# A change to a kernel

A Trainium2 kernel in raw Bass. Each change is traced through the code before it is run; then its result is given, and at the end why.

## The inputs

From the reference program:

~~~python
kernel_name = 'mk_conv_preact_d4_conv_nhwc32_r2_df3bb2'
~~~

The reference program's inputs, by name, type and shape:

~~~text
x: float32 [32, 32, 32, 32]
L0_conv_weight: float32 [1, 32, 32, 32, 32, 9]
L0_conv_bias_p: float32 [1, 32, 32, 32]
L0_conv_gamma: float32 [32]
L0_conv_beta: float32 [32]
L1_conv_weights: float32 [32, 32, 32, 32, 3, 3]
L2_conv_weight: float32 [1, 32, 32, 32, 32, 9]
L2_conv_bias_p: float32 [1, 32, 32, 32]
L2_conv_gamma: float32 [32]
L2_conv_beta: float32 [32]
L3_conv_weight: float32 [32, 32, 560, 32]
L3_conv_idx_a: int32 [496]
L3_conv_idx_b: int32 [496]
~~~

## The kernel

This version passes the check below. Parts that the changes do not touch are left out, as marked.

~~~python
from contextlib import ExitStack
import concourse.bass as bass
from concourse import mybir
F32 = mybir.dt.float32
F16 = mybir.dt.float16
BF16 = mybir.dt.bfloat16
I32 = mybir.dt.int32
ALU = mybir.AluOpType
ACT = mybir.ActivationFunctionType
X = mybir.AxisListType.X
P = 128
B = C = H = W = 32
G = 4
V = 32 // G
TAPS = 3
STATE = V * W * B
BLOCK = W * B
BLOCKS = 8
PIECES = 4
COLS = W // PIECES
CHUNKS = BLOCKS * PIECES
KINDS = 3
REACH = TAPS * C
CHUNK = KINDS * COLS * REACH
PIECE = COLS * B
ABS_DVE = 2048
SLOTS = 8
FIRST_SLOT = (0, 0, 4)
FRONT = 8
XSLOTS = 4
GN_COUNT = C * H * 2
BN_COUNT = B * H * W
GN_EPS = 1e-5
BN_EPS = 1e-5
HALF_SCALE = 1024.0
MASKS = 2
PAIRS = W * (W - 1) // 2
FEATS = 2 * W + PAIRS
PT = 4
TILED = PT * P
SQUARES = TILED - PAIRS
C4 = 4
NK = V * C // C4
POS = G * C4
FCOL = POS * B
PART = C * B
KPART = C // C4
GROUP = 4
NGROUP = NK // GROUP
WSLOTS = 4
WSTEP = PT * POS * W
HALF = GROUP // 2
GT = GROUP * PT
GCOLS = GROUP * C4 * B
OWN = HALF * C4 * W
ASLOTS = 2
BSLOTS = 4
FSLOTS = 8
LSLOTS = 3
TILES = NK * PT
PILED = 5
def build(nc, x, w_conv, bias, gamma_beta, w_pairs, w_own, mats, sel_rows, sel_index, split, out):
    ctx = ExitStack()
    with ctx:
        def sb(name, shape, dt):
            return ctx.enter_context(nc.sbuf_tensor(name, shape, dt))
        def sem(name):
            return ctx.enter_context(nc.semaphore(name))
        def sems(name, n):
            return [sem(f"{name}{i}") for i in range(n)]
        state_a = sb("state_a", [P, STATE + BLOCK], F32)
        state_b = sb("state_b", [P, STATE + BLOCK], F32)
# ... lines 73 to 85 left out
        MB = BLOCKS * B
# ... lines 87 to 98 left out
        rest = as_f32[:, CHUNK:CHUNK + PIECES * PIECE].rearrange("p (j n) -> p j n", j=PIECES)
        sq_row = as_f32[:, 3 * CHUNK // 2:3 * CHUNK // 2 + BLOCK].rearrange("p (h n) -> p h n", h=2)
        sq_out = stats[:, 0, :]
        sel_i = as_f32[:, 0:TILED].bitcast(I32)
        flat = wring.rearrange("p s n -> p (s n)")
        first = SLOTS // 2 * CHUNK
        wpairs = flat[:, first:first + WSLOTS * WSTEP].rearrange("p (s n) -> p s n", s=WSLOTS)
        own_w = flat[:, 0:4 * OWN].rearrange("p (h k n) -> p h k n", h=2, k=2)
        own_x, own_xsq = (flat[:, 4 * OWN + k * GCOLS:4 * OWN + (k + 1) * GCOLS] for k in range(2))
        first = 4 * OWN + 2 * GCOLS
        parts = flat[:, first:first + 4 * PART].bitcast(F16).rearrange("p (s g n) -> p s g n", s=2, g=G)
        flat16 = signs.rearrange("p s n -> p (s n)")
        hi_lo = flat16[:, 0:4 * PART].rearrange("p (s k n) -> p s k n", s=2, k=2)
        ring = flat16[:, 4 * PART:4 * PART + GROUP * FCOL].rearrange("p (s n) -> p s n", s=GROUP)
        feats = state_b[:, 0:FSLOTS * FCOL].rearrange("p (s n) -> p s n", s=FSLOTS)
        left = state_b[:, FSLOTS * FCOL:(FSLOTS + LSLOTS) * FCOL].rearrange("p (s n) -> p s n", s=LSLOTS)
        BESIDE = (FSLOTS + LSLOTS) * FCOL
        xn = state_b[:, BESIDE:BESIDE + 2 * PART].rearrange("p (s n) -> p s n", s=2)
        psum = ctx.enter_context(nc.psum_tensor("psum", [P, 8, 512], F32))
# ... lines 118 to 137 left out
        squares = sems("squares", 4)
        gn_red = sems("gn_red", 4)
        piled = sem("piled")
# ... lines 141 to 165 left out
        lo_split = sem("lo_split")
        squared = sem("squared")
        split_out = sems("split_out", V)
        parts_in = sems("parts_in", V)
        ring_made = sem("ring_made")
        pairs_in = sems("pairs_in", WSLOTS)
        own_in = sems("own_in", 2)
        own_copied = sem("own_copied")
        own_used = sem("own_used")
        gathered = sem("gathered")
        left_made = sem("left_made")
        feats_made = sem("feats_made")
        mixed = sem("mixed")
        result_made = sem("result_made")
        out_sem = sem("out_sem")
        block = ctx.enter_context(nc.Block())
        states = [(state_a, state_b), (state_a, state_b), (state_b, state_a)]
        def blk(t, m):
            return t[:, m * BLOCK:(m + 1) * BLOCK]
        def rows_of(t, e):
            return t[:, e * 512:(e + 1) * 512]
        def normed(layer, m, j):
            aux = states[layer][1]
            first = (m + 1) * BLOCK + j * PIECE
            return aux[:, first:first + PIECE]
        def at(e):
            return (e % 2, e // 2) if e < FRONT else divmod(e, PIECES)
        def order(m, j):
            return 2 * j + m if m < 2 else PIECES * m + j
        def needed(n):
            m, j = divmod(n, PIECES)
            return order(min(m + 1, BLOCKS - 1), j)
        def slot(layer, n):
            return (n + FIRST_SLOT[layer]) % (PIECES if layer == 1 else SLOTS)
        def loads(layer, n):
            if layer == 0:
                return n // SLOTS + 1
            if layer == 1:
                return CHUNKS // SLOTS + n // PIECES + 1
            early = CHUNKS // SLOTS + (CHUNKS // PIECES if slot(2, n) < PIECES else 0)
            return early + n // SLOTS + 1
        def wait_normed(eng, layer, e):
            if layer == 1 and e < FRONT:
                eng.wait_ge(front_made, FRONT + e + 1)
            else:
                eng.wait_ge(norm_made[layer], e + 1 - (FRONT if layer == 1 else 0))
        def normalise(eng, layer, e):
            m, j = at(e)
# ... lines 214 to 224 left out
        def halves(layer, e):
            m, j = at(e)
            return normed(layer, m, j).bitcast(F16).rearrange("p (k n) -> p k n", k=2)
        @block.sync
        def _(sp):
            def load_weights(layer, n):
                s = slot(layer, n)
                sp.dma_start(wring[:, s, :], w_conv[layer][n]).then_inc(w_in[s], 16)
            def load_pairs(k):
                sp.dma_start(wpairs[:, k % WSLOTS, :], w_pairs[k]).then_inc(pairs_in[k % WSLOTS], 16)
            def load_own(grp, half):
                sp.dma_start(own_w[:, half, :, :], w_own[grp, half]).then_inc(own_in[half], 16)
            def signed(n):
                sp.wait_ge(signs_made, n + 1)
                sp.wait_ge(abs_made, n + 1)
            for m in range(BLOCKS):
                sp.dma_start(blk(state_a, m), blk(x, m)).then_inc(x_in[m], 16)
            sp.dma_start(mats_sb[:, :, :], mats).then_inc(mats_in, 16)
            for n in range(CHUNKS):
                if n >= SLOTS:
                    signed(n - SLOTS)
                load_weights(0, n)
            for n in range(CHUNKS):
                if n < PIECES:
                    signed(CHUNKS - SLOTS + n)
                else:
                    sp.wait_ge(conv_done, CHUNKS + n - PIECES + 1)
                load_weights(1, n)
                if n >= CHUNKS // 2 and n % PIECES == 0:
# ... lines 254 to 256 left out
            for n in range(PIECES, CHUNKS):
                if n < SLOTS:
                    sp.wait_ge(conv_done, 2 * CHUNKS - SLOTS + n + 1)
                else:
                    signed(CHUNKS + n - SLOTS)
                load_weights(2, n)
            signed(2 * CHUNKS - PIECES - 1)
            for k in range(WSLOTS):
                load_pairs(k)
            signed(2 * CHUNKS - 1)
            for half in range(2):
                load_own(0, half)
            def put_split(i):
                sp.wait_ge(hi_split, i + 1)
                sp.wait_ge(lo_split, i + 1)
                sp.dma_start(split[i].rearrange("k p n -> p k n"), hi_lo[:, i % 2, :, :]).then_inc(split_out[i], 16)
            def get_parts(i):
                sp.wait_ge(split_out[i], 16)
                if i >= 2:
                    sp.wait_ge(ring_made, (i - 1) * KPART)
                for side in range(2):
                    for k in range(2):
                        first = (2 * side + k) * W
                        sp.dma_start(parts[first:first + W, i % 2, :, :],
                                     split[i, k].rearrange("(g w) n -> w g n", g=G)).then_inc(parts_in[i], 16)
            for i in range(2):
                put_split(i)
                get_parts(i)
            for k in range(NK):
                sp.wait_ge(mixed, PT * (k + 1))
                if k + WSLOTS < NK:
                    load_pairs(k + WSLOTS)
                grp, half = k // GROUP, k % GROUP // HALF
                if k % HALF == 0 and grp + 1 < NGROUP:
                    sp.wait_ge(own_used, 2 * grp + half + 1)
                    load_own(grp + 1, half)
                if k % (2 * GROUP) == 2 * GROUP - 1 and (grp + 3) // 2 < V:
                    put_split((grp + 3) // 2)
                if k % (2 * GROUP) == 0 and 2 <= grp // 2 + 1 < V:
                    get_parts(grp // 2 + 1)
                if k % HALF == 1 and k > HALF:
                    done = k // HALF
                    sp.wait_ge(result_made, 2 + done)
                    cols = slice((done - 1) * HALF * C4 * B, done * HALF * C4 * B)
                    sp.dma_start(out[:, cols], state_a[:, cols]).then_inc(out_sem, 16)
            sp.wait_ge(result_made, 2 + 2 * NGROUP)
            cols = slice((2 * NGROUP - 1) * HALF * C4 * B, 2 * NGROUP * HALF * C4 * B)
            sp.dma_start(out[:, cols], state_a[:, cols]).then_inc(out_sem, 16)
            sp.wait_ge(out_sem, 16 * 2 * NGROUP)
        @block.gpsimd
        def _(pool):
            for dst, src in [(sel_i, sel_index), (row_id[:, :], sel_rows), (gb_sb[:, :], gamma_beta),
                             (bias_sb[0][:, :], bias[0]), (bias_sb[1][:, :], bias[1])]:
                pool.dma_start(dst, src).then_inc(consts_in, 16)
            pool.memset(nothing, 0.0).then_inc(nothing_set, 1)
            centre = [0]
            def xn_of(layer, e, made):
                if layer != 1:
                    pool.wait_ge(norm_made[layer], e - XSLOTS + 1)
                sub, mul = normalise(pool, layer, e)
                sub().then_inc(centred, 1)
                centre[0] += 1
                pool.wait_ge(centred, centre[0])
                mul().then_inc(made, 1)
            def low_half(layer, e):
                pool.wait_ge(hi_made, CHUNKS * (layer // 2) + e + 1)
                hv = halves(layer, e)
                pool.tensor_tensor(hv[:, 1, :], xn_ring[:, e % XSLOTS, :], hv[:, 0, :], ALU.subtract).then_inc(norm_made[layer], 1)
            def copy_near(layer, n):
                m, j = divmod(n, PIECES)
                wait_normed(pool, layer, order(m, j))
                if n >= PIECES:
                    pool.wait_ge(conv_done, CHUNKS * layer + n - PIECES + 1)
                dst, src = near[:, j, :], normed(layer, m, j)
                if layer != 1:
                    dst, src = dst.bitcast(F16), src.bitcast(F16)
                pool.tensor_copy(dst, src).then_inc(near_made, 1)
            for layer in range(3):
                pool.wait_ge(gn_ready[layer], 1)
                ready = 0
                for n in range(CHUNKS):
# ... lines 338 to 342 left out
                            low_half(layer, e - 1)
                        if layer != 1 and e == CHUNKS - 1:
                            low_half(layer, e)
                    ready = max(ready, upto)
                    copy_near(layer, n)
            def copy_ring(k):
                if k % (2 * GROUP) == 0:
                    pool.wait_ge(parts_in[k // GROUP // 2], 16 * 2 * 2)
                if k >= GROUP:
                    pool.wait_ge(gathered, (k - GROUP + 1) * PT)
                pool.tensor_copy(ring[:, k % GROUP, :].rearrange("p (g n) -> p g n", g=G),
                                 parts[:, k // KPART % 2, :, k % KPART * C4 * B:(k % KPART + 1) * C4 * B]).then_inc(ring_made, 1)
            def copy_own(grp):
                pool.wait_ge(part_made, grp // 2 + 1)
                if grp:
                    pool.wait_ge(own_used, 2 * grp)
                pool.tensor_copy(own_x, xn[:, grp // 2 % 2, grp % 2 * GCOLS:(grp % 2 + 1) * GCOLS]).then_inc(own_copied, 1)
            for i in range(1, PILED):
                pool.wait_ge(squares[3], i + 1)
                if i > 1:
                    pool.wait_ge(piled, i - 1)
                pool.tensor_tensor(blk(state_b, 0), blk(state_b, 0), blk(state_b, i), ALU.add).then_inc(piled, 1)
            m_op, r_op = (t[:, 0:B].unsqueeze(1).to_broadcast([P, C, B]) for t in (mean, rstd))
            def normalise_part(i):
                if i >= 2:
                    pool.wait_ge(squared, 2 * (i - 1))
                    pool.wait_ge(hi_split, i - 1)
                    pool.wait_ge(lo_split, i - 1)
                    pool.wait_ge(own_copied, 2 * (i - 1))
                dst, src = (t.rearrange("p (c b) -> p c b", b=B) for t in (xn[:, i % 2, :], state_a[:, i * PART:(i + 1) * PART]))
                pool.tensor_tensor(dst, src, m_op, ALU.subtract).then_inc(part_centred, 1)
                pool.wait_ge(part_centred, i)
                pool.tensor_tensor(dst, dst, r_op, ALU.mult).then_inc(part_made, 1)
            pool.wait_ge(part_made, 1)
            normalise_part(1)
            for grp in range(NGROUP):
                copy_ring(grp * GROUP)
                copy_ring(grp * GROUP + 1)
                copy_own(grp)
                if grp % 2 and grp // 2 + 2 < V:
                    normalise_part(grp // 2 + 2)
                copy_ring(grp * GROUP + 2)
                copy_ring(grp * GROUP + 3)
        CONSTS = 16 * 5
        @block.scalar
        def _(act):
            def take_root(out, inv, nth):
                act.wait_ge(inverse, nth)
                act.activation(out, inv, ACT.Sqrt).then_inc(root, 1)
            def square(layer):
                st, aux = states[layer]
                for m in range(BLOCKS):
                    if layer == 0:
                        act.wait_ge(x_in[m], 16)
                    else:
                        act.wait_ge(state_done[0], m + 1)
                    act.activation(blk(aux, m), blk(st, m), ACT.Square).then_inc(squares[layer], 1)
            def sign_of(layer, n):
                done = CHUNKS * (layer // 2) + n
                act.wait_ge(w_in[slot(layer, n)], 16 * loads(layer, n))
                if done:
                    act.wait_ge(signs_made, done)
                act.activation(unused[:, :], wring[:, slot(layer, n), ABS_DVE:], ACT.Abs, accum_out=abs_sums[:, CHUNKS + n:CHUNKS + n + 1])
                act.activation(signs[:, n % PIECES, :], wring[:, slot(layer, n), :], ACT.Sign).then_inc(signs_made, 1)
            def high_half(layer, e):
                if e < FRONT:
                    act.wait_ge(front_made, FRONT * layer + e + 1)
                else:
                    act.wait_ge(xn_made, (CHUNKS - FRONT) * (layer // 2) + e - FRONT + 1)
                act.activation(halves(layer, e)[:, 0, :], xn_ring[:, e % XSLOTS, :], ACT.Copy).then_inc(hi_made, 1)
            def load_beyond(layer, n):
                m, j = divmod(n, PIECES)
                wait_normed(act, layer, needed(n))
                for quad, other in ((0, m + 1), (G - 1, m - 1)):
                    q = slice(quad * C, (quad + 1) * C)
                    src = normed(layer, other, j)[q, :] if 0 <= other < BLOCKS else nothing[q, :]
                    act.dma_start(beyond[q, j, :], src).then_inc(beyond_in[j], 16)
            def used(layer, n):
                if n >= PIECES:
                    act.wait_ge(conv_done, CHUNKS * layer + n - PIECES + 1)
            def square_half(layer, e):
                m = layer // 2
                if e or m:
                    act.wait_ge(rows_squared, 2 * BLOCKS * m + e)
                act.wait_ge(bank_free[e % 2], 1 + BLOCKS * layer + e // 2 + 1)
                act.activation(sq_out, rows_of(states[layer][1], e), ACT.Square,
                               accum_out=square_sums[:, e:e + 1]).then_inc(rows_squared, 1)
            def square_row(e):
                act.wait_ge(bank_free[e % 2], 1 + BLOCKS + e // 2 + 1)
                if e >= 2:
                    act.wait_ge(row_summed, e - 1)
                act.activation(sq_row[:, e % 2, :], rows_of(state_b, e), ACT.Square).then_inc(row_squared, 1)
            act.wait_ge(nothing_set, 1)
            for layer in range(3):
# ... lines 437 to 483 left out
                for m in range(MASKS, BLOCKS):
                    act.wait_ge(relu_made[m2], m + 1)
                    act.activation(blk(scratch, m), blk(scratch, m), ACT.Sign).then_inc(masks_made[m2], 1)
            for i in range(V):
                act.wait_ge(transposed, i + 1)
                act.activation(blk(state_b, i), blk(state_a, i), ACT.Square).then_inc(squares[3], 1)
            take_root(rstd[:, 0:B], tmp_a[:, 0:B], 6)
            def high(i):
                act.wait_ge(part_made, i + 1)
                if i >= 2:
                    act.wait_ge(split_out[i - 2], 16)
                act.activation(hi_lo[:, i % 2, 0, :], xn[:, i % 2, :], ACT.Copy, scale=HALF_SCALE).then_inc(hi_split, 1)
            def square_own(grp):
                act.wait_ge(part_made, grp // 2 + 1)
                if grp:
                    act.wait_ge(own_used, 2 * grp)
                act.activation(own_xsq, xn[:, grp // 2 % 2, grp % 2 * GCOLS:(grp % 2 + 1) * GCOLS],
                               ACT.Square).then_inc(squared, 1)
            high(0)
            square_own(0)
            high(1)
            for n in range(TILES):
                grp, t = n // GT, n % GT
                if t == GT // 2 + 3 and grp + 1 < NGROUP:
                    square_own(grp + 1)
                if t == GT // 2 + 5 and grp % 2 and grp // 2 + 2 < V:
                    high(grp // 2 + 2)
                act.wait_ge(gathered, n + 1)
                if n >= LSLOTS:
                    act.wait_ge(feats_made, n - LSLOTS + 1)
                act.activation(left[:, n % LSLOTS, :], psum[:, n % ASLOTS, :], ACT.Copy,
                               scale=1.0 / HALF_SCALE / HALF_SCALE).then_inc(left_made, 1)
        @block.vector
        def _(dve):
            chain = [0]
            def link(ins):
                chain[0] += 1
                ins.then_inc(dve_chain, 1)
                dve.wait_ge(dve_chain, chain[0])
            def inverse_root(out, var, tmp, eps, nth):
                link(dve.tensor_scalar(var, var, eps, None, ALU.add))
                dve.reciprocal(tmp, var).then_inc(inverse, 1)
                dve.wait_ge(root, nth)
                link(dve.tensor_tensor(tmp, out, out, ALU.mult))
                link(dve.tensor_tensor(tmp, tmp, var, ALU.mult))
                link(dve.tensor_scalar(tmp, tmp, -0.5, 1.5, ALU.mult, ALU.add))
                link(dve.tensor_tensor(out, out, tmp, ALU.mult))
            dve.memset(sc[:, :], 0.0).then_inc(bank_free[0], 1)
            dve.memset(abs_sums[:, :], 0.0).then_inc(sums_cleared, 1)
            dve.memset(row_sums[:, 0:1], 0.0).then_inc(bank_free[1], 1)
            dve.memset(row_sums[:, 1:2], 0.0).then_inc(result_made, 2)
            dve.wait_ge(consts_in, CONSTS)
            dve.tensor_scalar(sel[:, :], sel_i, row_id[:, 0:1], None, ALU.is_equal).then_inc(sel_made, 1)
            def sum_rows(side, src, m, layer):
                dve.tensor_reduce(red[:, side, m * B:(m + 1) * B], blk(src, m).rearrange("p (h b) -> p b h", b=B), X,
                                  ALU.add).then_inc(gn_red[layer], 1)
            for layer in range(3):
                st, scratch = states[layer]
                if layer < 2:
                    for m in range(BLOCKS + 1):
# ... lines 544 to 546 left out
                        if m:
                            dve.wait_ge(squares[layer], m)
                            sum_rows(1, scratch, m - 1, layer)
                dve.wait_ge(gn_sums[layer], 1)
# ... lines 551 to 556 left out
                inverse_root(rs, tb, ta, GN_EPS, (1, 3, 4)[layer])
                dve.tensor_scalar(rs, rs, 1.0 if layer == 1 else HALF_SCALE, None, ALU.mult).then_inc(gn_ready[layer], 1)
                dve.wait_ge(gn_ready[layer], 1)
                for e in range(FRONT):
# ... lines 561 to 565 left out
                if layer == 1:
                    link(dve.memset(sums, 0.0))
                    link(dve.memset(sums_sq, 0.0))
                    for e in range(2 * BLOCKS):
# ... lines 570 to 572 left out
                        dve.transpose(rows_of(scratch, e).rearrange("p (w b) -> p w b", b=B),
                                      psum[:, h, :].rearrange("p (w o) -> p w o", o=C)).then_inc(bank_free[h], 1)
                        dve.wait_ge(bank_free[h], 1 + BLOCKS + m + 1)
                        link(dve.tensor_tensor(sums[:, cols], sums[:, cols], rows_of(scratch, e), ALU.add))
                        dve.wait_ge(row_squared, e + 1)
                        dve.tensor_tensor(sums_sq[:, cols], sums_sq[:, cols], sq_row[:, h, :], ALU.add).then_inc(row_summed, 1)
                        dve.wait_ge(row_summed, e + 1)
                    continue
# ... lines 581 to 585 left out
                def evacuate(e):
                    m, h = divmod(e, 2)
                    raw = rows_of(scratch, e).rearrange("p (w b) -> p w b", b=B)
                    dve.wait_ge(conv_done, CHUNKS * layer + PIECES * m + 3 + h)
                    dve.transpose(raw, psum[:, h, :].rearrange("p (w o) -> p w o", o=C)).then_inc(bank_free[h], 1)
                    dve.wait_ge(bank_free[h], 1 + BLOCKS * layer + m + 1)
                    dve.tensor_reduce(row_sums[:, e * 16:(e + 1) * 16], raw, X, ALU.add).then_inc(rows_summed, 1)
                for n in range(CHUNKS):
                    dve.wait_ge(w_in[slot(layer, n)], 16 * loads(layer, n))
                    if n == 0 and m2:
                        dve.wait_ge(abs_red[0], 1)
                    dve.tensor_reduce(abs_sums[:, n:n + 1], wring[:, slot(layer, n), 0:ABS_DVE],
                                      X, ALU.add, apply_absolute_value=True).then_inc(abs_made, 1)
                    if n % PIECES == 3:
                        evacuate(2 * (n // PIECES))
# ... lines 601 to 604 left out
                dve.wait_ge(signs_made, CHUNKS * (m2 + 1))
                dve.tensor_reduce(abs_sum[:, :], abs_sums[:, :], X, ALU.add).then_inc(abs_red[m2], 1)
                dve.wait_ge(rows_summed, 2 * BLOCKS * (m2 + 1))
                link(dve.tensor_tensor(bias_sq, row_sums[:, :], bias_sb[m2][:, :], ALU.mult))
# ... lines 609 to 618 left out
                dve.scalar_tensor_tensor(sc[:, 3:4], sc[:, 24:25], sc[:, 0:1], sc[:, 23:24], ALU.mult,
                                         ALU.add).then_inc(bn_sums_in[m2], 1)
                dve.wait_ge(bn_sums[m2], 1)
                link(dve.tensor_scalar(sc[:, 6:8], psum[:, 4, 8:10], 1.0 / BN_COUNT, None, ALU.mult))
# ... lines 623 to 631 left out
                for m in range(BLOCKS):
                    y = blk(scratch, m).rearrange("p (r b) -> p r b", b=B)
                    off = offset[:, m * W:(m + 1) * W].unsqueeze(2).to_broadcast([P, W, B])
                    dve.scalar_tensor_tensor(y, y, sc[:, 25:26], off, ALU.mult, ALU.add).then_inc(bn_affine[m2], 1)
                for m in range(MASKS):
                    dve.wait_ge(relu_made[m2], m + 1)
                    dve.tensor_scalar(blk(scratch, m), blk(scratch, m), 0.0, None, ALU.is_gt).then_inc(masked[m2], 1)
                dve.wait_ge(relu_made[m2], BLOCKS)
                dve.tensor_reduce(sc[:, 13:14], relu_sums[:, :], X, ALU.add).then_inc(relu_red[m2], 1)
# ... lines 641 to 665 left out
            def low(i):
                dve.wait_ge(part_made, i + 1)
                dve.wait_ge(hi_split, i + 1)
                dve.scalar_tensor_tensor(hi_lo[:, i % 2, 1, :], xn[:, i % 2, :], HALF_SCALE, hi_lo[:, i % 2, 0, :],
                                         ALU.mult, ALU.subtract).then_inc(lo_split, 1)
            def add_result(half):
                dve.wait_ge(mixed, (half + 1) * HALF * PT)
                cols = slice(half * HALF * C4 * B, (half + 1) * HALF * C4 * B)
                dve.tensor_tensor(state_a[:, cols], psum[:, 6 + half % 2, 0:HALF * C4 * B], state_a[:, cols], ALU.add
                                  ).then_inc(result_made, 1)
            low(0)
            low(1)
            for n in range(TILES):
# ... lines 679 to 681 left out
                if n % (HALF * PT) == 3 and n > HALF * PT:
                    add_result(n // (HALF * PT) - 1)
                dve.wait_ge(left_made, n + 1)
                if n >= FSLOTS:
                    dve.wait_ge(mixed, n - FSLOTS + 1)
# ... lines 687 to 690 left out
        def _(pe):
            def conv(layer, it, j, started):
# ... lines 693 to 725 left out
                if not binary:
                    views = rest.rearrange("p j (q h b) -> p j q h b", q=2, b=B)
                    for q in range(2):
                        for g in range(G):
                            col = (2 * j + q) * P
                            last = pe.matmul(psum[g * B:(g + 1) * B, col // 512, col % 512:col % 512 + P], views[:, j, q, g, :],
                                             identity, start=False, stop=False, skip_group_check=True)
                last.then_inc(conv_done, 1)
            pe.wait_ge(mats_in, 16)
            for layer in range(3):
# ... lines 736 to 749 left out
                else:
                    pe.wait_ge(row_summed, 2 * BLOCKS)
                    for side, total in enumerate((sums, sums_sq)):
                        by_t = total.rearrange("p (q t b) -> p q t b", t=2, b=B)
                        for t in range(2):
                            last = pe.matmul(psum[:, 4 + side, :], everywhere, by_t[:, :, t, :], start=(t == 0), stop=(t == 1))
                last.then_inc(gn_sums[layer], 1)
                with pe.Fori(0, BLOCKS) as it:
                    started = set()
# ... lines 759 to 763 left out
                pe.wait_ge(abs_red[m], 1)
                pe.matmul(psum[:, 4, 0:1], everywhere, abs_sum[:, :], start=True, stop=True).then_inc(abs_total[m], 1)
                pe.wait_ge(bn_sums_in[m], 1)
                pe.matmul(psum[:, 4, 8:10], same_channel, sc[:, 2:4], start=True, stop=True).then_inc(bn_sums[m], 1)
                pe.wait_ge(relu_red[m], 1)
                pe.matmul(psum[:, 4, 24:25], everywhere, sc[:, 13:14], start=True, stop=True).then_inc(relu_total[m], 1)
            def squares_of(i):
                for h in range(2):
                    last = pe.matmul(psum[:, 5, :], same_pair, state_b[:, (2 * i + h) * 512:(2 * i + h + 1) * 512],
                                     start=(i == PILED and h == 0), stop=(i == 0 and h == 1))
                return last
            for i in range(V):
# ... lines 776 to 779 left out
                if i == V - 1:
                    last.then_inc(gn_acc[3], 1)
                if i > PILED:
                    pe.wait_ge(squares[3], i)
                    squares_of(i - 1)
            pe.wait_ge(squares[3], V)
            squares_of(V - 1)
            pe.wait_ge(piled, PILED - 1)
            squares_of(0).then_inc(gn_sums[3], 1)
            pe.wait_ge(sel_made, 1)
            def gather(j, t):
                if t % PT == 0:
                    pe.wait_ge(ring_made, j * GROUP + (t // PT + 1))
                for side in range(2):
                    half = slice(side * 2 * W, (side + 1) * 2 * W)
                    bank = (0, ASLOTS)[side] + t % (ASLOTS, BSLOTS)[side]
                    last = pe.matmul(psum[:, bank, :], sel[half, t % PT * P:(t % PT + 1) * P],
                                     ring[half, t // PT, :], start=True, stop=True)
                last.then_inc(gathered, 1)
            def own_terms(half):
                for k in range(2):
                    for c in range(HALF * C4):
                        n = half * HALF * C4 + c
                        for g in range(G):
                            q = slice(g * W, (g + 1) * W)
                            last = pe.matmul(psum[q, 6 + half, c * B:(c + 1) * B], own_w[q, half, k, c * W:(c + 1) * W],
                                             (own_x, own_xsq)[k][q, n * B:(n + 1) * B],
                                             start=(k == 0 and c == 0), stop=False, skip_group_check=True)
                last.then_inc(own_used, 1)
            def mix(j, t):
                s = t // PT
                if t % PT == 0:
                    pe.wait_ge(pairs_in[s], j * 16 + 16)
                pe.wait_ge(feats_made, j * GT + (t + 1))
                wt = wpairs[:, s, :].rearrange("p (t c g o) -> p t c g o", t=PT, c=C4, g=G)
                f = feats[:, t % FSLOTS, :].rearrange("p (g c b) -> p g c b", g=G, c=C4)
                for c in range(C4):
                    for g in range(G):
                        col = (s % HALF * C4 + c) * B
                        last = pe.matmul(psum[g * W:(g + 1) * W, 6 + s // HALF, col:col + B], wt[:, t % PT, c, g, :],
                                         f[:, g, c, :], start=False, stop=(t % (HALF * PT) == HALF * PT - 1),
                                         skip_group_check=True)
                last.then_inc(mixed, 1)
            def group(j, ahead):
                for t in range(GT):
                    if t == 0:
                        pe.wait_ge(own_copied, j + 1)
                        pe.wait_ge(squared, j + 1)
                    if t % (GT // 2) == 0:
                        pe.wait_ge(own_in[t // (GT // 2)], j * 16 + 16)
                        pe.wait_ge(result_made, j * 2 + (t // (GT // 2) + 1))
                    for n in range(t + ASLOTS, t + 2 * ASLOTS) if t % ASLOTS == 0 else ():
                        if n < GT or ahead:
                            pe.wait_ge(left_made, j * GT + (n - ASLOTS + 1))
                            if n < GT:
                                gather(j, n)
                            else:
                                gather(j + 1, n - GT)
                    if t % (GT // 2) == 0:
                        own_terms(t // (GT // 2))
                    mix(j, t)
            for t in range(ASLOTS):
                gather(0, t)
            with nc.Fori(0, NGROUP - 1, engines=bass.OrderedEngineSet([pe.engine]), head_slot={pe.engine: 0}) as j:
                group(j, True)
            group(NGROUP - 1, False)
def _chunks(np, w):
    m, j, q = (np.arange(n) for n in (BLOCKS, PIECES, G))
    row = np.zeros((BLOCKS, KINDS, G), int)
    tap = np.zeros((KINDS, G), int)
    for kind, quad, out_row, k in ((0, 0, 1, 0), (0, 1, 1, 1), (0, 2, 1, 2), (0, 3, 0, 0),
                                   (1, 0, 3, 2), (1, 1, 2, 0), (1, 2, 2, 1), (1, 3, 2, 2),
                                   (2, 0, 0, 1), (2, 1, 0, 2), (2, 2, 3, 0), (2, 3, 3, 1)):
        row[:, kind, quad] = PIECES * m + out_row
        tap[kind, quad] = k
    col = np.arange(W)[:, None] + np.arange(TAPS) - 1
    col_tap = np.broadcast_to(TAPS - 1 - np.arange(TAPS), (W, TAPS)).copy()
    col[0, 0], col_tap[0, 0] = 0, 0
    col[W - 1, TAPS - 1], col_tap[W - 1, TAPS - 1] = W - 1, TAPS - 1
    w = w[row, np.broadcast_to(tap, row.shape)]
    w = w[:, :, :, col, col_tap]
    w = w.reshape(BLOCKS, KINDS, G, PIECES, COLS, TAPS, C, C)
    return w.transpose(0, 3, 2, 6, 1, 4, 5, 7).reshape(CHUNKS, P, CHUNK)
def _rearranged(np, inputs):
    x = inputs["x"]
    xs = x.reshape(B, C, H, V, G).transpose(4, 1, 3, 2, 0).reshape(P, STATE)
    w0 = inputs["L0_conv_weight"].reshape(C, C, H, W, TAPS, TAPS).transpose(3, 5, 2, 4, 1, 0)
    w1 = inputs["L1_conv_weights"].transpose(0, 5, 1, 4, 3, 2)
    w2 = inputs["L2_conv_weight"].reshape(C, C, H, W, TAPS, TAPS).transpose(2, 4, 3, 5, 1, 0)
    w0, w1, w2 = (_chunks(np, w) for w in (w0, w1, w2))
    b0 = inputs["L0_conv_bias_p"].reshape(C, H, V, G).transpose(3, 0, 2, 1).reshape(P, BLOCKS * W)
    b2 = inputs["L2_conv_bias_p"].reshape(C, V, G, W).transpose(2, 0, 1, 3).reshape(P, BLOCKS * W)
    gb = np.stack([np.tile(inputs[n], G) for n in
                   ("L0_conv_gamma", "L0_conv_beta", "L2_conv_gamma", "L2_conv_beta")], axis=1)
    w3 = inputs["L3_conv_weight"].reshape(C // C4, C4, V, G, FEATS, W).transpose(0, 1, 3, 2, 4, 5)
    tiled = np.concatenate([w3[..., 2 * W:, :], w3[..., W:W + SQUARES, :]], axis=4).reshape(C // C4, C4, G, V, PT, P, W)
    pairs3 = tiled.transpose(3, 0, 5, 4, 1, 2, 6).reshape(NK, P, WSTEP)
    own3 = w3[..., :2 * W, :].reshape(C // C4 // GROUP, 2, HALF * C4, G, V, 2, W, W).copy()
    own3[:, :, :, :, :, 1, :SQUARES] = 0.0
    own3 = own3.transpose(4, 0, 1, 3, 6, 5, 2, 7).reshape(NGROUP, 2, P, 2 * OWN)
    p = np.arange(P)
    mats = np.stack([p[:, None] // (2 * C) == p // (2 * C), np.ones((P, P), bool), p[:, None] % C == p % C,
                     p[:, None] % C // 2 == p % C // 2, p[:, None] == p], axis=1).astype(np.float32)
    own = np.arange(SQUARES, dtype=np.int32)
    sides = [np.concatenate([inputs[n].astype(np.int32), own]) for n in ("L3_conv_idx_a", "L3_conv_idx_b")]
    index = np.repeat(np.stack(sides), 2 * W, axis=0)
    row = (np.arange(P) % W).astype(np.float32)[:, None]
    return {"x": xs, "w0": w0, "w1": w1, "w2": w2, "b0": b0, "b2": b2, "gb": gb, "pairs3": pairs3, "own3": own3,
            "mats": mats, "row": row, "index": index}
def kernel(**inputs):
    import numpy as np
    import concourse.bacc as bacc
    from concourse.bass_utils import run_bass_kernel_spmd as run
    arrays = {k: np.ascontiguousarray(v) for k, v in
              _rearranged(np, {k: np.asarray(v) for k, v in inputs.items()}).items()}
    nc = bacc.Bacc("TRN2", target_bir_lowering=False, num_devices=1)
    a = {k: nc.dram_tensor(f"in_{k}", v.shape, mybir.dt.from_np(v.dtype), kind="ExternalInput").ap()
         for k, v in arrays.items()}
    split = nc.dram_tensor("split", (V, 2, P, PART), F16, kind="Internal").ap()
    out = nc.dram_tensor("out_0", (P, STATE), F32, kind="ExternalOutput").ap()
    build(nc, a["x"], [a["w0"], a["w1"], a["w2"]], [a["b0"], a["b2"]], a["gb"], a["pairs3"], a["own3"], a["mats"],
          a["row"], a["index"], split, out)
    r = run(nc, [{f"in_{k}": v for k, v in arrays.items()}], core_ids=[0])
    got = r.results[0]["out_0"].reshape(G, W, V, C, B)
    return np.ascontiguousarray(got.transpose(4, 3, 2, 0, 1).reshape(B, C, H, W))
~~~

## The check

Each version is built for the chip and then run in the instruction-level simulator with its race detector on. The run must end, and the outputs must be finite and agree with the reference within bounds. A version can fail by a data race, a semaphore race, a deadlock, NaN or inf, wrong values, a read of memory that it has not written, or a refusal by the build. The simulator fills memory that was never written with NaN and refuses most reads of bytes that still belong to an earlier tile.

## Change 1, to the kernel above

~~~diff
--- before.py
+++ after.py
@@ -52,14 +52,16 @@
 HALF = GROUP // 2
 GT = GROUP * PT
 GCOLS = GROUP * C4 * B
-OWN = HALF * C4 * W
+OWN = G // 2 * C4 * W
+STEP = WSTEP + OWN
+HCOLS = HALF * C4 * B
 ASLOTS = 2
 BSLOTS = 4
 FSLOTS = 8
 LSLOTS = 3
 TILES = NK * PT
 PILED = 5
-def build(nc, x, w_conv, bias, gamma_beta, w_pairs, w_own, mats, sel_rows, sel_index, split, out):
+def build(nc, x, w_conv, bias, gamma_beta, w_pairs, mats, sel_rows, sel_index, split, out):
     ctx = ExitStack()
     with ctx:
         def sb(name, shape, dt):
@@ -102,10 +104,9 @@
         sel_i = as_f32[:, 0:TILED].bitcast(I32)
         flat = wring.rearrange("p s n -> p (s n)")
         first = SLOTS // 2 * CHUNK
-        wpairs = flat[:, first:first + WSLOTS * WSTEP].rearrange("p (s n) -> p s n", s=WSLOTS)
-        own_w = flat[:, 0:4 * OWN].rearrange("p (h k n) -> p h k n", h=2, k=2)
-        own_x, own_xsq = (flat[:, 4 * OWN + k * GCOLS:4 * OWN + (k + 1) * GCOLS] for k in range(2))
-        first = 4 * OWN + 2 * GCOLS
+        wsteps = flat[:, first:first + WSLOTS * STEP].rearrange("p (s n) -> p s n", s=WSLOTS)
+        own_x = flat[:, 0:2 * GCOLS].rearrange("p (u n) -> p u n", u=2)
+        first = 2 * GCOLS
         parts = flat[:, first:first + 4 * PART].bitcast(F16).rearrange("p (s g n) -> p s g n", s=2, g=G)
         flat16 = signs.rearrange("p s n -> p (s n)")
         hi_lo = flat16[:, 0:4 * PART].rearrange("p (s k n) -> p s k n", s=2, k=2)
@@ -169,7 +170,6 @@
         parts_in = sems("parts_in", V)
         ring_made = sem("ring_made")
         pairs_in = sems("pairs_in", WSLOTS)
-        own_in = sems("own_in", 2)
         own_copied = sem("own_copied")
         own_used = sem("own_used")
         gathered = sem("gathered")
@@ -231,9 +231,7 @@
                 s = slot(layer, n)
                 sp.dma_start(wring[:, s, :], w_conv[layer][n]).then_inc(w_in[s], 16)
             def load_pairs(k):
-                sp.dma_start(wpairs[:, k % WSLOTS, :], w_pairs[k]).then_inc(pairs_in[k % WSLOTS], 16)
-            def load_own(grp, half):
-                sp.dma_start(own_w[:, half, :, :], w_own[grp, half]).then_inc(own_in[half], 16)
+                sp.dma_start(wsteps[:, k % WSLOTS, :], w_pairs[k]).then_inc(pairs_in[k % WSLOTS], 16)
             def signed(n):
                 sp.wait_ge(signs_made, n + 1)
                 sp.wait_ge(abs_made, n + 1)
@@ -264,8 +262,6 @@
             for k in range(WSLOTS):
                 load_pairs(k)
             signed(2 * CHUNKS - 1)
-            for half in range(2):
-                load_own(0, half)
             def put_split(i):
                 sp.wait_ge(hi_split, i + 1)
                 sp.wait_ge(lo_split, i + 1)
@@ -286,10 +282,7 @@
                 sp.wait_ge(mixed, PT * (k + 1))
                 if k + WSLOTS < NK:
                     load_pairs(k + WSLOTS)
-                grp, half = k // GROUP, k % GROUP // HALF
-                if k % HALF == 0 and grp + 1 < NGROUP:
-                    sp.wait_ge(own_used, 2 * grp + half + 1)
-                    load_own(grp + 1, half)
+                grp = k // GROUP
                 if k % (2 * GROUP) == 2 * GROUP - 1 and (grp + 3) // 2 < V:
                     put_split((grp + 3) // 2)
                 if k % (2 * GROUP) == 0 and 2 <= grp // 2 + 1 < V:
@@ -346,29 +339,28 @@
                     ready = max(ready, upto)
                     copy_near(layer, n)
             def copy_ring(k):
-                if k % (2 * GROUP) == 0:
+                if k % (2 * GROUP) == 0 and k < NK:
                     pool.wait_ge(parts_in[k // GROUP // 2], 16 * 2 * 2)
                 if k >= GROUP:
                     pool.wait_ge(gathered, (k - GROUP + 1) * PT)
                 pool.tensor_copy(ring[:, k % GROUP, :].rearrange("p (g n) -> p g n", g=G),
                                  parts[:, k // KPART % 2, :, k % KPART * C4 * B:(k % KPART + 1) * C4 * B]).then_inc(ring_made, 1)
-            def copy_own(grp):
+            def copy_own(grp, half):
                 pool.wait_ge(part_made, grp // 2 + 1)
                 if grp:
-                    pool.wait_ge(own_used, 2 * grp)
-                pool.tensor_copy(own_x, xn[:, grp // 2 % 2, grp % 2 * GCOLS:(grp % 2 + 1) * GCOLS]).then_inc(own_copied, 1)
-            for i in range(1, PILED):
-                pool.wait_ge(squares[3], i + 1)
-                if i > 1:
-                    pool.wait_ge(piled, i - 1)
-                pool.tensor_tensor(blk(state_b, 0), blk(state_b, 0), blk(state_b, i), ALU.add).then_inc(piled, 1)
+                    pool.wait_ge(own_used, GROUP * (grp - 1) + HALF * (half + 1))
+                first = grp % 2 * GCOLS + half * HCOLS
+                for g in range(G):
+                    q = g % 2 * 2 * W
+                    pool.tensor_copy(own_x[q:q + W, g // 2, half * HCOLS:(half + 1) * HCOLS],
+                                     xn[g * W:(g + 1) * W, grp // 2 % 2, first:first + HCOLS]).then_inc(own_copied, 1)
             m_op, r_op = (t[:, 0:B].unsqueeze(1).to_broadcast([P, C, B]) for t in (mean, rstd))
             def normalise_part(i):
                 if i >= 2:
-                    pool.wait_ge(squared, 2 * (i - 1))
+                    pool.wait_ge(squared, 4 * G * (i - 1))
                     pool.wait_ge(hi_split, i - 1)
                     pool.wait_ge(lo_split, i - 1)
-                    pool.wait_ge(own_copied, 2 * (i - 1))
+                    pool.wait_ge(own_copied, 4 * G * (i - 1))
                 dst, src = (t.rearrange("p (c b) -> p c b", b=B) for t in (xn[:, i % 2, :], state_a[:, i * PART:(i + 1) * PART]))
                 pool.tensor_tensor(dst, src, m_op, ALU.subtract).then_inc(part_centred, 1)
                 pool.wait_ge(part_centred, i)
@@ -378,11 +370,13 @@
             for grp in range(NGROUP):
                 copy_ring(grp * GROUP)
                 copy_ring(grp * GROUP + 1)
-                copy_own(grp)
+                copy_own(grp, 0)
+                copy_ring(grp * GROUP + 2)
+                copy_ring(grp * GROUP + 3)
+                copy_own(grp, 1)
                 if grp % 2 and grp // 2 + 2 < V:
                     normalise_part(grp // 2 + 2)
-                copy_ring(grp * GROUP + 2)
-                copy_ring(grp * GROUP + 3)
+            copy_ring(NK)
         CONSTS = 16 * 5
         @block.scalar
         def _(act):
@@ -493,19 +487,24 @@
                 if i >= 2:
                     act.wait_ge(split_out[i - 2], 16)
                 act.activation(hi_lo[:, i % 2, 0, :], xn[:, i % 2, :], ACT.Copy, scale=HALF_SCALE).then_inc(hi_split, 1)
-            def square_own(grp):
+            def square_own(grp, half, g):
                 act.wait_ge(part_made, grp // 2 + 1)
                 if grp:
-                    act.wait_ge(own_used, 2 * grp)
-                act.activation(own_xsq, xn[:, grp // 2 % 2, grp % 2 * GCOLS:(grp % 2 + 1) * GCOLS],
-                               ACT.Square).then_inc(squared, 1)
+                    act.wait_ge(own_used, GROUP * (grp - 1) + HALF * (half + 1))
+                first = grp % 2 * GCOLS + half * HCOLS
+                q = g % 2 * 2 * W + W
+                act.activation(own_x[q:q + W, g // 2, half * HCOLS:(half + 1) * HCOLS],
+                               xn[g * W:(g + 1) * W, grp // 2 % 2, first:first + HCOLS], ACT.Square).then_inc(squared, 1)
             high(0)
-            square_own(0)
+            for g in range(G):
+                square_own(0, 0, g)
             high(1)
             for n in range(TILES):
                 grp, t = n // GT, n % GT
-                if t == GT // 2 + 3 and grp + 1 < NGROUP:
-                    square_own(grp + 1)
+                if 1 <= t <= G:
+                    square_own(grp, 1, t - 1)
+                if GT // 2 <= t < GT // 2 + G and grp + 1 < NGROUP:
+                    square_own(grp + 1, 0, t - GT // 2)
                 if t == GT // 2 + 5 and grp % 2 and grp // 2 + 2 < V:
                     high(grp // 2 + 2)
                 act.wait_ge(gathered, n + 1)
@@ -796,22 +795,21 @@
                     last = pe.matmul(psum[:, bank, :], sel[half, t % PT * P:(t % PT + 1) * P],
                                      ring[half, t // PT, :], start=True, stop=True)
                 last.then_inc(gathered, 1)
-            def own_terms(half):
-                for k in range(2):
-                    for c in range(HALF * C4):
-                        n = half * HALF * C4 + c
-                        for g in range(G):
-                            q = slice(g * W, (g + 1) * W)
-                            last = pe.matmul(psum[q, 6 + half, c * B:(c + 1) * B], own_w[q, half, k, c * W:(c + 1) * W],
-                                             (own_x, own_xsq)[k][q, n * B:(n + 1) * B],
-                                             start=(k == 0 and c == 0), stop=False, skip_group_check=True)
+            def own_terms(s):
+                w = wsteps[:, s, WSTEP:STEP].rearrange("p (u c o) -> p u c o", u=2, c=C4)
+                for c in range(C4):
+                    n = s * C4 + c
+                    col = (s % HALF * C4 + c) * B
+                    for g in range(G):
+                        q = slice(g % 2 * 2 * W, (g % 2 + 1) * 2 * W)
+                        last = pe.matmul(psum[g * W:(g + 1) * W, 6 + s // HALF, col:col + B], w[q, g // 2, c, :],
+                                         own_x[q, g // 2, n * B:(n + 1) * B],
+                                         start=(s % HALF == 0 and c == 0), stop=False, skip_group_check=True)
                 last.then_inc(own_used, 1)
             def mix(j, t):
                 s = t // PT
-                if t % PT == 0:
-                    pe.wait_ge(pairs_in[s], j * 16 + 16)
                 pe.wait_ge(feats_made, j * GT + (t + 1))
-                wt = wpairs[:, s, :].rearrange("p (t c g o) -> p t c g o", t=PT, c=C4, g=G)
+                wt = wsteps[:, s, 0:WSTEP].rearrange("p (t c g o) -> p t c g o", t=PT, c=C4, g=G)
                 f = feats[:, t % FSLOTS, :].rearrange("p (g c b) -> p g c b", g=G, c=C4)
                 for c in range(C4):
                     for g in range(G):
@@ -820,29 +818,28 @@
                                          f[:, g, c, :], start=False, stop=(t % (HALF * PT) == HALF * PT - 1),
                                          skip_group_check=True)
                 last.then_inc(mixed, 1)
-            def group(j, ahead):
+            def group(j):
                 for t in range(GT):
-                    if t == 0:
-                        pe.wait_ge(own_copied, j + 1)
-                        pe.wait_ge(squared, j + 1)
                     if t % (GT // 2) == 0:
-                        pe.wait_ge(own_in[t // (GT // 2)], j * 16 + 16)
-                        pe.wait_ge(result_made, j * 2 + (t // (GT // 2) + 1))
+                        half = t // (GT // 2)
+                        pe.wait_ge(own_copied, j * 2 * G + G * (half + 1))
+                        pe.wait_ge(squared, j * 2 * G + G * (half + 1))
+                        pe.wait_ge(result_made, j * 2 + (half + 1))
+                    if t % PT == 0:
+                        pe.wait_ge(pairs_in[t // PT], j * 16 + 16)
                     for n in range(t + ASLOTS, t + 2 * ASLOTS) if t % ASLOTS == 0 else ():
-                        if n < GT or ahead:
-                            pe.wait_ge(left_made, j * GT + (n - ASLOTS + 1))
-                            if n < GT:
-                                gather(j, n)
-                            else:
-                                gather(j + 1, n - GT)
-                    if t % (GT // 2) == 0:
-                        own_terms(t // (GT // 2))
+                        pe.wait_ge(left_made, j * GT + (n - ASLOTS + 1))
+                        if n < GT:
+                            gather(j, n)
+                        else:
+                            gather(j + 1, n - GT)
+                    if t % PT == 0:
+                        own_terms(t // PT)
                     mix(j, t)
             for t in range(ASLOTS):
                 gather(0, t)
-            with nc.Fori(0, NGROUP - 1, engines=bass.OrderedEngineSet([pe.engine]), head_slot={pe.engine: 0}) as j:
-                group(j, True)
-            group(NGROUP - 1, False)
+            with nc.Fori(0, NGROUP, engines=bass.OrderedEngineSet([pe.engine]), head_slot={pe.engine: 0}) as j:
+                group(j)
 def _chunks(np, w):
     m, j, q = (np.arange(n) for n in (BLOCKS, PIECES, G))
     row = np.zeros((BLOCKS, KINDS, G), int)
@@ -874,9 +871,10 @@
     w3 = inputs["L3_conv_weight"].reshape(C // C4, C4, V, G, FEATS, W).transpose(0, 1, 3, 2, 4, 5)
     tiled = np.concatenate([w3[..., 2 * W:, :], w3[..., W:W + SQUARES, :]], axis=4).reshape(C // C4, C4, G, V, PT, P, W)
     pairs3 = tiled.transpose(3, 0, 5, 4, 1, 2, 6).reshape(NK, P, WSTEP)
-    own3 = w3[..., :2 * W, :].reshape(C // C4 // GROUP, 2, HALF * C4, G, V, 2, W, W).copy()
+    own3 = w3[..., :2 * W, :].reshape(C // C4, C4, V, G // 2, 2, 2, W, W).copy()
     own3[:, :, :, :, :, 1, :SQUARES] = 0.0
-    own3 = own3.transpose(4, 0, 1, 3, 6, 5, 2, 7).reshape(NGROUP, 2, P, 2 * OWN)
+    own3 = own3.transpose(2, 0, 4, 5, 6, 3, 1, 7).reshape(NK, P, OWN)
+    pairs3 = np.concatenate([pairs3, own3], axis=2)
     p = np.arange(P)
     mats = np.stack([p[:, None] // (2 * C) == p // (2 * C), np.ones((P, P), bool), p[:, None] % C == p % C,
                      p[:, None] % C // 2 == p % C // 2, p[:, None] == p], axis=1).astype(np.float32)
@@ -884,7 +882,7 @@
     sides = [np.concatenate([inputs[n].astype(np.int32), own]) for n in ("L3_conv_idx_a", "L3_conv_idx_b")]
     index = np.repeat(np.stack(sides), 2 * W, axis=0)
     row = (np.arange(P) % W).astype(np.float32)[:, None]
-    return {"x": xs, "w0": w0, "w1": w1, "w2": w2, "b0": b0, "b2": b2, "gb": gb, "pairs3": pairs3, "own3": own3,
+    return {"x": xs, "w0": w0, "w1": w1, "w2": w2, "b0": b0, "b2": b2, "gb": gb, "pairs3": pairs3,
             "mats": mats, "row": row, "index": index}
 def kernel(**inputs):
     import numpy as np
@@ -897,7 +895,7 @@
          for k, v in arrays.items()}
     split = nc.dram_tensor("split", (V, 2, P, PART), F16, kind="Internal").ap()
     out = nc.dram_tensor("out_0", (P, STATE), F32, kind="ExternalOutput").ap()
-    build(nc, a["x"], [a["w0"], a["w1"], a["w2"]], [a["b0"], a["b2"]], a["gb"], a["pairs3"], a["own3"], a["mats"],
+    build(nc, a["x"], [a["w0"], a["w1"], a["w2"]], [a["b0"], a["b2"]], a["gb"], a["pairs3"], a["mats"],
           a["row"], a["index"], split, out)
     r = run(nc, [{f"in_{k}": v for k, v in arrays.items()}], core_ids=[0])
     got = r.results[0]["out_0"].reshape(G, W, V, C, B)
~~~

### Trace

1. The hunks in order.
 - Constants: `OWN` becomes 2·4·32 = 256, `STEP = WSTEP + OWN` = 2304, `HCOLS` = 256; `w_own` leaves the arguments.
 - SBUF views: `wsteps` replaces `wpairs`; `own_w` and `own_xsq` go; `own_x` becomes `[P, 2, 512]` at the start of `flat`; `parts` now starts at 1024.
 - Semaphores: `own_in` goes.
 - sync: `load_own` and its waits go; `load_pairs` moves 2304 columns.
 - gpsimd: `copy_ring` gets a `k < NK` guard, `copy_own(grp, half)` makes four 32-partition copies, the loop over `range(1, PILED)` goes, the `normalise_part` counts change, the group order changes, and `copy_ring(NK)` is added.
 - scalar: `square_own(grp, half, g)` writes 32 partitions of `own_x`.
 - tensor: `own_terms(s)` runs with K = 64 into banks 6 and 7; the `pairs_in` wait moves; the peeled last group goes.
 - host: `own3` gets a new reshape and is joined to `pairs3`.

2. Does `wsteps` fit? `CHUNK` = 3·8·96 = 2304, so the view starts at 4·2304 = 9216 and spans 4·2304 columns, ending at 18432 = 8·2304, exactly the end of `wring`. The first four loads follow `signed(2 * CHUNKS - PIECES - 1)`, chunk 27 of layer 2. Chunks 24 to 27 use slots (n+4)%8 = 4 to 7, and 28 to 31 use 0 to 3. The bytes are free; `signed` waits on both readers, `signs_made` and `abs_made`.

3. Do `own_x` and `parts` overlap? `own_x` covers columns 0 to 1023; `parts` covers 1024 to 5119, below 9216. `get_parts` still comes after `signed(2 * CHUNKS - 1)`. No overlap.

4. Who fills `own_x` for `own_terms`? Pool writes partitions 0-31 (g even) or 64-95 (g odd) at u = g//2; ACT writes 32-63 or 96-127. The K = 64 read of `q` covers both. Per half each engine posts 4 increments. PE waits for `j * 2 * G + G * (half + 1)`: group 0 gives 4 and 8, group 15 gives 124 and 128. Totals are 16·2·4 = 128. These match.

5. Is `own_x` overwritten early? The writer for (grp, half) waits for `own_used` >= 4(grp-1) + 2(half+1). For grp 1, half 0 that is 2: steps s = 0, 1 of group 0, the readers of columns 0-255. For half 1 it is 4. Matmuls complete in program order by the Trainium skill's TensorE page, so the increment on the last one covers the rest. Closed.

6. Is `xn` released correctly? `normalise_part(2)` waits for 16 on `squared` and `own_copied`: groups 0 and 1 post 2·2·4 = 16 each. It is called after `copy_own(1, 1)`. ACT's last squares of group 1 sit at t = 1 to 4 of that group. PE needs only 12 for half 0, and ACT does not need part 2 until t = 8 of group 1, so no cycle shows there.

7. PSUM flags: `start=(s % HALF == 0 and c == 0)` puts one `first_mm` per bank and quadrant g, as g selects output partitions g·32. For s = 1 nothing is cleared. The zero region is bank × quadrant (the Trainium skill's PSUM page), so four quadrants keep separate groups. `result_made` still guards the bank before the first write.

8. The unpeeled last group: j = 15, n = 16, 17 calls `gather(16, 0)`, waiting `ring_made` >= 65. `copy_ring(64)` supplies it: ring slot 0, parts slot 64//8%2 = 0, columns 0-127, already written. It waits for `gathered` >= 61·4 = 244, reached in group 15. PE waits for `left_made` up to 15·16 + 16 = 256 = `TILES`, which ACT reaches. No deadlock from this.

9. The partition-shifting copies (g = 1: 32-63 to 64-95) start on quadrant boundaries and stay within SBUF. Whether Pool accepts a shifted output the Trainium skill does not say plainly; this stays a small risk.

10. The removed block on gpsimd carried `pool.tensor_tensor(blk(state_b, 0), blk(state_b, 0), blk(state_b, i), ALU.add).then_inc(piled, 1)`. For i = 1 to 4 that posted 4 increments. Which waits go with them? Inside the block, `pool.wait_ge(piled, i - 1)`, gone too. On PE, outside every hunk: `pe.wait_ge(piled, PILED - 1)`, which is 4, then `squares_of(0).then_inc(gn_sums[3], 1)`. Does anything else post on `piled`? No other printed line does, and the four removed posts equalled the wait exactly. The added lines post only `own_copied`, `squared`, `ring_made`, `own_used` and existing counters. So `piled` stays at 0 and PE stops at that wait.

11. What follows from PE stopping? `gn_sums[3]` is never posted and no `gather` is issued, so `gathered` stays 0. ACT stops at the latest at `act.wait_ge(gathered, n + 1)`; sync's final `out_sem` wait needs `mixed` and `result_made` and never ends. The lines that form `mean` and `rstd` for this stage are left out, but PE's stop does not rest on them. Also, `squares_of(i - 1)` runs only for i > `PILED`, plus `squares_of(V - 1)`: blocks 5, 6, 7. Blocks 1 to 4 reach the sum only through the pile, so their squares would be missing even without the wait.

12. Host layout, remaining place. `w3` is transposed to (C//C4, C4, G, V, FEATS, W): `tiled` reshapes it as `G, V`, and so did the old `own3`. The new one is `reshape(C // C4, C4, V, G // 2, 2, 2, W, W)`, which reads flat index g·8 + v as v'·4 + g'. For g = 0, v = 4 the weights land at v' = 1, g' = 0. The own-term weights would go to the wrong positions, a finite wrong-value fault. The total size matches (256 columns), so `pairs3` concatenates to (64, 128, 2304) without an error.

13. Ranking. The layout fault and the missing squares show only in finished outputs. The `piled` wait is met first and holds on every schedule: four increments required, none posted. No earlier refusal or race was found in the changed lines. The forecast is that the run never ends, with PE waiting on `piled`.

Verdict before the run: it deadlocks (chance of passing: 2 in 100).

### Result

The version deadlocked.

~~~text
DeadlockException: Deadlock detected!
simulate(): machine quiescent with 49 timeline(s) still parked — deadlock:
  core 0 I-1248: parked on SemWait { wait: SyncWait { sync_type: semaphore, id: 192, ant_name: Some("part_made"), wait_mode: sem_ge_imm, wait_value: Some(1), wait_reg: None }, receive_overhead_ns: 35 }
  core 0 I-2667: parked on SemWait { wait: SyncWait { sync_type: semaphore, id: 188, ant_name: Some("inverse"), wait_mode: sem_ge_imm, wait_value: Some(6), wait_reg: None }, receive_overhead_ns: 8 }
[cut]
~~~

## Trying a fix

Step 10 found this fault: PE needs `piled` at 4. Behind it, Pool waits for `part_made` 1 and ACT's `take_root` for `inverse` 6, likely fed by DVE past `gn_sums[3]`; the cut hides PE's line. Restore the four pile additions; mend step 12's swapped axes too.

~~~diff
--- before.py
+++ after.py
@@ -355,4 +355,9 @@
                     pool.tensor_copy(own_x[q:q + W, g // 2, half * HCOLS:(half + 1) * HCOLS],
                                      xn[g * W:(g + 1) * W, grp // 2 % 2, first:first + HCOLS]).then_inc(own_copied, 1)
+            for i in range(1, PILED):
+                pool.wait_ge(squares[3], i + 1)
+                if i > 1:
+                    pool.wait_ge(piled, i - 1)
+                pool.tensor_tensor(blk(state_b, 0), blk(state_b, 0), blk(state_b, i), ALU.add).then_inc(piled, 1)
             m_op, r_op = (t[:, 0:B].unsqueeze(1).to_broadcast([P, C, B]) for t in (mean, rstd))
             def normalise_part(i):
@@ -872,7 +877,7 @@
     tiled = np.concatenate([w3[..., 2 * W:, :], w3[..., W:W + SQUARES, :]], axis=4).reshape(C // C4, C4, G, V, PT, P, W)
     pairs3 = tiled.transpose(3, 0, 5, 4, 1, 2, 6).reshape(NK, P, WSTEP)
-    own3 = w3[..., :2 * W, :].reshape(C // C4, C4, V, G // 2, 2, 2, W, W).copy()
+    own3 = w3[..., :2 * W, :].reshape(C // C4, C4, G // 2, 2, V, 2, W, W).copy()
     own3[:, :, :, :, :, 1, :SQUARES] = 0.0
-    own3 = own3.transpose(2, 0, 4, 5, 6, 3, 1, 7).reshape(NK, P, OWN)
+    own3 = own3.transpose(4, 0, 3, 5, 6, 2, 1, 7).reshape(NK, P, OWN)
     pairs3 = np.concatenate([pairs3, own3], axis=2)
     p = np.arange(P)
~~~

The four increments meet the wait for 4, and blocks 1 to 4 rejoin the squares. The host array now orders rows as parity of g, kind, w and columns as u, c, o, which is what `own_terms` reads; the total stays 256 columns. The remaining risk lies in what the deadlock hid: partition-shifted Pool and ACT copies, K = 64 matmuls and left-out users of the enlarged `wsteps`. The handshake counts agree, so a pass is likelier than not. Chance of passing: 85 in 100.

The patched version failed with a data race.

~~~text
RaceCondition: Serialization hazard (Pool instruction with Q7 core 2 reading SBUF partitions 32-47 then Pool instruction with Q7 core 0 reading SBUF partitions 32-47): the earlier instruction is Pool instruction #323 and engine Pool is only synchronized with Pool instructions through #320 when the current instruction issues; two Q7 cores both reading, or both writing, the same 16 SBUF partitions at the same time can corrupt data and hang the Pool engine (seen on trn2 hardware). Make the Pool engine wait for the earlier instruction's completion before it issues the current one.
Earlier instruction:
I-1264 :  PL TensorCopy out=[dt.float16@signs_set+4608:[[9216, 128], [1, 512]]] in=[dt.float16@wring_set+2176:[[36864, 128], [1024, 4], [1, 128]]]  update:S[ring_made]++1
Current instruction:
[cut]
~~~

### A second try, on top of the first

The deadlock is gone; a fault it hid now shows, the Pool side of the shift in step 9. I-1264 is `copy_ring(1)`: fp16 column 2176 is `parts` at 2·1024 plus 128. It spans 128 partitions, so core 2 reads 32-47. The current instruction is cut, but the `g = 1` copy of `copy_own(0, 0)` next reads `xn[32:64]`, and cores count from its start partition, so core 0 reads 32-47. No wait on `ring_made` separates them. Going back, the next full-width copy can likewise meet the shifted copies, which both read and write there. The change split `copy_own` by quadrant without these waits. Each call needs one before and one after; the four copies themselves give every partition to one core, and restoring full-width copies would undo the K = 64 layout.

~~~diff
--- before.py
+++ after.py
@@ -350,4 +350,5 @@
                 if grp:
                     pool.wait_ge(own_used, GROUP * (grp - 1) + HALF * (half + 1))
+                pool.wait_ge(ring_made, GROUP * grp + HALF * (half + 1))
                 first = grp % 2 * GCOLS + half * HCOLS
                 for g in range(G):
@@ -355,4 +356,5 @@
                     pool.tensor_copy(own_x[q:q + W, g // 2, half * HCOLS:(half + 1) * HCOLS],
                                      xn[g * W:(g + 1) * W, grp // 2 % 2, first:first + HCOLS]).then_inc(own_copied, 1)
+                pool.wait_ge(own_copied, G * (2 * grp + half + 1))
             for i in range(1, PILED):
                 pool.wait_ge(squares[3], i + 1)
~~~

Two ring copies precede half 0 of a group and four precede half 1, so `ring_made` reaches 4·grp + 2·(half + 1) from instructions already issued. The wait on `own_copied` likewise counts four finished copies per call, up to 128. Neither can deadlock, and both sides of the narrow copies become ordered. What remains is a fault in values or in the K = 64 matmuls that this early stop still hides; the recounted layout makes that less likely. Chance of passing: 86 in 100.

The patched version passed the check.

The pass confirms the waits around `copy_own` together with the restored pile and the `own3` axes; neither the pile nor the axes was tested alone, and it was not run on a chip. The patch cures: finished instructions now separate the two core mappings. It gives up some overlap on Pool, including that of the `g = 0` copy, whose cores match a full-width copy's. The K = 64 layout and the single loop stay. Two details of the second try need correcting. The copies with g above 0 read partitions 32-127 but write only 0-31 and 64-95, so at 32-47 they only read. Not every call lacked an order behind it: after the second half of groups 1, 3, 5, 7, 9 and 11, the wait for `own_copied` in `normalise_part` already covered every copy issued, and the added wait repeats it there.

## Why change 1 failed

The first rule comes from the code: a wait for 4 with no increment cannot pass. A chip would hang as well, since the engines synchronise only through semaphores. The deleted Pool loop had supplied both the four increments and the squares of blocks 1 to 4, which reach the sum only through block 0.

The second rule is the Trainium skill's, on its GPSIMD page: consecutive Pool instructions are not a barrier between Q7 cores, and a core starts the next one when its own share is finished. Two cores may then meet on the same 16 partitions, which the check refuses when both read or both write. Before the change every copy of `copy_own` spanned all 128 partitions, so each core kept its own 16 throughout and needed no wait here. A copy that starts at partition 32, 64 or 96 breaks that match.

The trace in hindsight. The forecast was right, and step 10 decided it. The recounts hold: 244 for `copy_ring(64)`, 65 for `ring_made`, 256 for `left_made`, 128 for `own_copied`. The message puts ACT's stop earlier than `gathered`, at `inverse` >= 6, which step 11's "at the latest" allows. The lines that lead from `gn_sums[3]` to that count are left out, so this link is inferred.

Step 6 has one wrong detail: "ACT does not need part 2 until t = 8 of group 1". The squares at t = 8 need `part_made` >= 2, which is part 1; part 2 is first needed by `high(2)` at t = 13. Its finding of no cycle stands.

Step 12's `own3` fault is real in the code but was not run alone. Step 9 asked whether Pool accepts a shifted output; the simulator accepts it in the patched version. The trace did not ask whether shifted copies need order against full-width ones. The deadlock hid that, and the first try's run showed it.

To carry over. When a change deletes a block that posts on a semaphore, search the other engines for waits on that name and recount what still posts, as with `piled` here. When a host reshape regroups axes, check the flat order with one index such as g = 0, v = 4. When a Pool copy is split by quadrant, recount which core touches each partition, and order the copies whose cores differ against the Pool instructions before and after them that touch the same partitions.
